# A change to a kernel

A Trainium2 kernel in raw Bass. Each change is traced through the code before it is run; then its result is given, and at the end why.

## The kernel

This version passes the check below. Parts that the changes do not touch are left out, as marked.

~~~python
from contextlib import ExitStack
import numpy as np
import concourse.bass as bass
from concourse import mybir
F32 = mybir.dt.float32
F16 = mybir.dt.float16
BF16 = mybir.dt.bfloat16
I32 = mybir.dt.int32
U32 = mybir.dt.uint32
ALU = mybir.AluOpType
ACT = mybir.ActivationFunctionType
AX = mybir.AxisListType
RMAX = bass.bass_isa.ReduceOp.max
P = 128
EPS = 1e-5
PASSES = ((0, 0), (0, 1), (1, 0))
def decoder_layer(nc, t_in, out):
    x_d, ctx_d = t_in["x"], t_in["ctx_4096"]
    NB, S, D = x_d.shape
    CTX = ctx_d.shape[1]
# ... lines 21 to 24 left out
    KC = D // P
    HC = HD // P
    GB = 4
    NG = NB // GB
    TG = GB * S
    NT = NB * S
    NI = -(-FF // P)
    FP = NI * P
# ... lines 33 to 35 left out
    CP = [min(P, CTX - c * P) for c in range(-(-CTX // P))]
    CC = len(CP)
    XS = 1024.0
# ... lines 39 to 43 left out
    assert NG == 4 and NB % GB == 0 and TG <= 512 and D == 2 * HALF and NI % 2 == 0 and TT % 2 == 0 and KC == 8 and LASTC == P // 2
    assert 4 * GU == 32 and 3 * GD <= 64 and GD <= 32 and FF // 8 * GU == 64 * QZ and GU * FF % P == 0 and FF % 64 == 0
    x1_d = nc.dram_tensor("x1_scratch", (NT, D), F32).ap()
    x2_d = nc.dram_tensor("x2_scratch", (NT, D), F32).ap()
    x1p_d = nc.dram_tensor("x1_parts_scratch", (NT, 2 * D), F16).ap()
    wd_d = nc.dram_tensor("down_weights_scratch", (NI - 2, P, 2 * D), F16).ap()
    h_d = nc.dram_tensor("h_scratch", (TT, P, NI, 2, P), F16).ap()
# ... lines 51 to 54 left out
    with ExitStack() as ctx:
# ... lines 56 to 61 left out
        def carve(byte, shape, dt):
            size = {F32: 4, I32: 4, U32: 4, F16: 2, BF16: 2}[dt]
            n = int(np.prod(shape)) * size
            assert byte % 4 == 0 and n % 4 == 0 and byte + n <= ARENA, (byte, n)
            v = arena[:, byte // 4:(byte + n) // 4]
            if dt is not F32:
                v = v.bitcast(dt)
            if len(shape) == 2:
                v = v.rearrange("p (a b) -> p a b", b=shape[1])
            elif len(shape) == 3:
                v = v.rearrange("p (a b c) -> p a b c", b=shape[1], c=shape[2])
            elif len(shape) == 4:
                v = v.rearrange("p (a b c d) -> p a b c d", b=shape[1], c=shape[2], d=shape[3])
            return v
        at_x2t = 0
        at_tab = at_x2t + KC * NT * 4
        at_rest = at_tab + 4 * 2 * D + 2 * FP + 2 * 2 * D
        at_xs = at_rest
        at_xt = at_xs + 2 * D * 4
        at_yo = at_xt + KC * TG * 4
        at_gt = at_yo + 2 * D * 4
        at_m = at_gt + KC * TG * 4
        at_ctx = at_m + KC * D * 4
        at_ctxt = at_ctx + 3 * CC * D * 4
        CTXP = CC * P
        at_pt3 = at_ctxt + KC * CTXP * 4
        at_ub = at_pt3 + CC * S * 4
        x2t = carve(at_x2t, [2, KC, NT], F16)
        wk = carve(at_x2t, [KC, D], F32)
        wq = [carve(at_x2t + KC * D * 4 + i * KC * P * 4, [KC, P], F32) for i in range(2)]
        sel = [carve(at_tab + m * 4 * P, [2, P], BF16) for m in range(2)]
        tabc = [carve(at_tab + 8 * P + s * 8 * P, [2, 2 * P], BF16) for s in range(2)]
        selc = carve(at_tab + 24 * P, [P], BF16)
        tab_d = carve(at_tab + 28 * P, [D], BF16)
        xr3 = carve(at_tab + 28 * P + 2 * D, [2, D], F32)
        g_f = carve(at_tab + 28 * P + 10 * D, [2 * S], F32)
        x1p = carve(at_tab + 28 * P + 2 * D, [2, 2, D], F16)
        assert at_tab + 28 * P + 10 * D + 8 * S <= at_rest
        yo = carve(at_yo, [2, D], F32)
        xtp = carve(at_xt, [2, KC, TG], F16)
        gtp = carve(at_gt, [2, KC, TG], F16)
        acc_u = carve(at_ctxt, [D], F32)
        part = carve(at_ctxt + 4 * D, [D], F32)
        acc_v = carve(at_ub, [D], F32)
        qkt = carve(at_gt, [2 * HC, TG], F32)
        pr = carve(at_gt + 2 * HC * TG * 4, [GB, S], F32)
        pt = carve(at_gt + (2 * HC + 1) * TG * 4, [GB, S], F32)
        otp = carve(at_gt + (2 * HC + 2) * TG * 4, [2, HC, TG], F16)
        m32 = carve(at_m - 8 * D, [KC, D], F32)
        mp = carve(at_m, [KC, 2, D], F16)
        wqkv = carve(at_m - 2 * 3 * HD * 4, [KC, 3 * HD], F32)
        wqp = carve(at_m, [KC, 2, 3 * HD], F16)
        wo = carve(at_xs, [HC, D], F32)
        wop = carve(at_m + KC * 3 * HD * 4, [HC, 2, D], F16)
        xs = carve(at_ctx, [GB, D], F32)
        v_sb = carve(at_ctx + GB * D * 4, [GB, HD], F32)
# ... lines 118 to 128 stand in the diff
        at_tmp = at_ctx + (GB + 2) * D * 4 + HD * 4
        idx_b = carve(at_tmp, [2, D], BF16)
        idx_w = carve(at_tmp + 4 * D, [FF], BF16)
        assert at_tmp + 4 * D + 2 * FF <= at_ctxt
        at_low = at_x2t + (KC * D + 2 * KC * P) * 4
        flat = [t_in[f"L0_ffn_{m}_scales"].shape[0] * t_in[f"L0_ffn_{m}_scales"].shape[1] // P
                for m in ("gate", "up", "down")]
        NFL = sum(flat)
        at_fl = [sum(flat[:m]) for m in range(4)]
        s_all = carve(at_low, [NFL], F32)
        parts = carve(at_low + 4 * NFL, [3, NFL], BF16)
        NZ = [QZ, GD * D // 8 // P]
        qz = [carve(at_low + 10 * NFL + 4 * sum(NZ[:m]), [NZ[m]], U32) for m in range(2)]
        at_zi = at_low + 10 * NFL + 4 * sum(NZ)
        z_int = [carve(at_zi + 32 * sum(NZ[:m]), [8 * NZ[m]], U32) for m in range(2)]
        at_zb = at_zi + 32 * sum(NZ)
        z_bf = [carve(at_zb + 16 * sum(NZ[:m]), [8 * NZ[m]], BF16) for m in range(2)]
        at_ix = at_zb + 16 * sum(NZ)
        NX = (2 * KC, FF // 64)
        x_int = [carve(at_ix + 8 * sum(NX[:m]), [NX[m]], I32) for m in range(2)]
        x_neg = [carve(at_ix + 8 * sum(NX[:m]) + 4 * NX[m], [NX[m]], F32) for m in range(2)]
        at_xb = at_ix + 8 * sum(NX)
        x_bf = [carve(at_xb, [NX[0]], BF16), carve(at_xb + 2 * NX[0], [NX[1] + 1], BF16)]
        sel_w = carve(at_xb + 2 * sum(NX) + 2, [FP], BF16)
        assert at_xb + 2 * sum(NX) + 2 + 2 * FP <= at_tab
        SUMS = KC * NT * 4
        xsum = [carve(at_rest + i * SUMS // 2, [2, KC, NF], F16) for i in range(2)]
        at_f = at_rest + SUMS
        wgu = [None, None]
        wgu[0] = carve(at_f, [4 * OPS, 2, P], F16)
        at_f += OPS * 8 * P * 2
        wf32 = carve(at_f, [OPS * HALF], F32)
# ... lines 161 to 168 stand in the diff
        at_f += NT * 4
        wgu[1] = carve(at_f, [4 * OPS, 2, P], F16)
        at_spare = at_f + 8 * D
        at_f += OPS * 8 * P * 2
        wds = [carve(at_f + i * 4 * D, [2, D], F16) for i in range(2)]
        at_f += 8 * D
        h_f = carve(at_f, [TG], F32)
        g_a = [carve(at_f + (1 + i) * TG * 4, [TG], F32) for i in range(2)]
        g_b, g_c, g_d = [carve(at_f + (3 + i) * TG * 4, [TG], F32) for i in range(3)]
        g_act = g_a[0]
        up_c = wf32[:, D:D + TG]
        assert at_f + 6 * TG * 4 <= ARENA and at_f + 2 * TG * 4 <= ARENA - 4 * D
        at_pair = at_tab + 28 * P + 2 * D
        xab = [carve(at_pair + i * 4 * D, [D], F32) for i in range(2)]
        tsum = [wf32[:, 4 * HALF:4 * HALF + D], carve(ARENA - 4 * D, [D], F32)]
        xabp = [carve(at_spare, [2, D], F16), carve(at_pair + 8 * D, [2, D], F16)]
        assert at_pair + 12 * D <= at_rest
        NWT = 14
        wdt = [carve(at_rest + (1 - k) * SUMS // 2, [NWT // 2, 2, D], F16) for k in range(2)]
        wdb = carve(at_x2t + 16 * D, [NI - 2 - NWT, 2, D], F16)
        assert NWT * 4 * D <= SUMS and 16 * D + (NI - 2 - NWT) * 4 * D <= at_tab
# ... lines 190 to 195 left out
        ht = [carve(at, [NI, 2, P], F16) for at in (at_pair, at_rest + SUMS)]
        assert NI * 4 * P <= at_rest - at_pair and NI * 4 * P <= OPS * 8 * P * 2
# ... lines 198 to 220 left out
        cmx, cm1, pwc = col("cmx", CC + 1), col("cm1"), col("pwc")
        fc, il, ia = col("fc", GB), col("il", GB), col("ia", GB)
# ... lines 223 to 227 left out
        assert used[0] <= 192, used[0]
# ... lines 229 to 235 left out
        s_w0 = sem("wqkv_low_chunks_in"); s_w1 = sem("wqkv_high_chunks_in"); s_wo = sem("wo_in")
# ... lines 237 to 249 left out
        s_ch = sem("ctx_hi_ready"); s_cl = sem("ctx_lo_ready"); s_cm = sem("ctx_max_ready")
# ... lines 251 to 269 left out
        s_cx = [sem(f"ctx_chunk{c}_in") for c in range(CC)]
        s_ct = [sem(f"ctxT_slot{i}_in") for i in range(2)]; s_due = sem("ctxT_due")
        s_g = sem("g_in_psum"); s_ge = sem("g_copied"); s_re = sem("row_term_ready")
        s_l = sem("logits_in_psum"); s_le = sem("logits_copied"); s_rb = sem("row_term_with_biases")
        s_lm = sem("logit_max")
        s_ex3 = sem("exp3_done"); s_rc3 = sem("recip3_ready")
        s_pt3 = sem("p3T_in_psum"); s_ph = sem("p3T_hi_ready"); s_pl = sem("p3T_lo_ready")
        s_at = sem("attended_in_psum")
        s_y3 = sem("sum3_ready"); s_hi = sem("x2_hi_ready"); s_lo = sem("x2_lo_ready")
        s_x2t = sem("x2T_in"); s_x2f = sem("x2_f32_permuted")
        s_qw = [sem(f"qw_in{i}") for i in range(2)]; s_tc = [sem(f"tabc_in{i}") for i in range(2)]
        s_qd = sem("qw_down_in")
        s_ga = sem("gather_in_psum"); s_wf = sem("weights_f32_ready"); s_dq = sem("dequant_step")
        s_z = sem("no_low_part"); s_wh = sem("weights_hi_ready"); s_wl = sem("weights_lo_ready")
        s_uo = sem("last_up_copied"); s_gp = sem("gate_in_psum"); s_up = sem("up_in_psum")
        s_si = sem("silu_ready"); s_hf = sem("h_f32_ready"); s_hh = sem("h_hi_ready"); s_hl = sem("h_lo_ready")
        s_ho = [sem(f"h_out{i}") for i in range(2)]
        s_ht = [sem(f"hT_in{i}") for i in range(2)]; s_h0 = sem("hT_of_tile0_in")
        s_xf = [sem(f"x2_in{i}") for i in range(2)]
        s_d = sem("down_in_psum"); s_y5 = sem("sum5_ready"); s_n5 = sem("rows5_normalised")
        s_fin = [sem(f"final_out{i}") for i in range(2)]
        s_pr, PR0 = s_qk, 2 * HC * NG
        s_cp, CP0 = s_qke, 2 * HC * NG
        s_ad, AD0 = s_w, 2 * NB
        s_cmb, CM0 = s_oh, HC * NG
        s_tx, TX0 = s_xr[0], 8 * NB
        s_tb, TB0 = s_xb, NB
        s_th, TH0 = s_ol, HC * NG
        s_tl, TL0 = s_woh, HC
        s_tt, TT0 = s_xs[0:2], 16 * NG
        s_wds, WS0 = s_xs[2:4], 16 * NG
        s_wdl, WL0 = s_x1t[0:6], 32
        s_hlast, HL0 = s_x1t[6], 32
        block = ctx.enter_context(nc.Block())
        def rows(ap, n):
            return ap[bass.ds(n * S, S), :]
        x_rows = x_d.rearrange("b s d -> (b s) d")
        NLN = 2 * NB
        NGATHER = 3 * NI - 1
        def down_no(i):
            if isinstance(i, int) and i >= NI - 2:
                return NGATHER - NI + i
            return 3 * i + 4
        def is_last(i):
            return isinstance(i, int) and i == NI - 1
        def chunk_in(n, c):
            return (32 if c == CC - 1 else 16) * (n + 1)
        def known(n, limit):
            return isinstance(n, int) and n < limit
        def batches(g, has):
# ... lines 320 to 325 stand in the diff
            return psum[:, 0:2048] if known(q, 2) else psum[:, 2048:4096]
        def mixed_banks(s, b):
            return [bk[(2 * s + 3 * b + k) % 4][:, 0:TG] for k in range(4)]
        NPAIR = NB // 2
        def pair(i, k):
            return [2 * i + k] if i < NP and k < 2 else []
        MIXED_ORDER = (2, 0, 3, 1)
        def half_of(p, i):
            t = MIXED_ORDER[p] if mixed(i) else p
            return t, t // 2, p < 2 if mixed(i) else p % 2 == 0
        T = {}
        @block.vector
        def _(dve):
            for i in range(2):
                dve.sem_inc(s_yout[i], 16)
                dve.sem_inc(s_x1o[i], 16)
                dve.sem_inc(s_ho[i], 32)
                dve.sem_inc(s_fin[i], 16)
            dve.sem_inc(s_hf, 2)
            dve.sem_inc(s_hl, 1)
            dve.sem_inc(s_hh, 1)
            def norm_stats(y, k, summed, first):
# ... lines 348 to 352 left out
                dve.sem_inc(s_seen, 1)
# ... lines 354 to 370 left out
            def x_max(g):
                for b in range(GB):
                    dve.wait_ge(s_xs[b], 16 * g + 16)
                dve.tensor_reduce(xmx[0:S, :], xs[0:S, :, :].rearrange("p b d -> p (b d)"), AX.X, ALU.max,
                                  apply_absolute_value=True).then_inc(s_xm, 1)
            def x_factor(g):
                k = [0]
                def step(ins):
                    ins.then_inc(s_xf1, 1)
# ... lines 380 to 382 left out
                if known(g, 1):
                    w_step(dve.tensor_reduce(xmr, bk[4][:, 0:P], AX.X, ALU.max))
# ... lines 385 to 388 left out
            def group_factors(g):
                k = [0]
                def step(ins):
                    ins.then_inc(s_gf, 1)
# ... lines 393 to 399 left out
            def self_attention(g, more, beside=()):
# ... lines 401 to 409 left out
                dve.tensor_reduce(mx1[0:S, :], bk[2][0:S, 0:TG].rearrange("p (b k) -> p b k", b=GB), AX.X,
# ... lines 411 to 458 left out
            def step(ins):
                ins.then_inc(s_t, 1)
                steps[0] += 1
                dve.wait_ge(s_t, steps[0])
            def table_rows():
                dve.wait_ge(s_tin[0], 144)
                for m in range(3):
                    step(dve.tensor_reduce(amx[:, m:m + 1], s_all[:, at_fl[m]:at_fl[m + 1]], AX.X, ALU.max,
# ... lines 467 to 474 left out
            def row_numbers():
# ... lines 476 to 496 left out
                for j in range(8):
                    step(dve.memset(four[:, j:j + 1].bitcast(U32), 15 << (4 * j)))
            def table_parts():
# ... lines 500 to 525 left out
                for s in range(2):
                    step(dve.memset(tabc[s].rearrange("p a b -> p (a b)").bitcast(U32), 0))
                step(dve.memset(tab_d.bitcast(U32), 0))
# ... lines 529 to 539 left out
            def w_step(ins):
                ins.then_inc(s_wf1, 1)
# ... lines 542 to 548 left out
            def wo_split():
                dve.wait_ge(s_wo, 16)
                dve.tensor_reduce(wmx[:, 2:3], wo.rearrange("p c n -> p (c n)"), AX.X, ALU.max,
# ... lines 552 to 560 left out
            def w_max(h):
                dve.wait_ge((s_w0, s_w1)[h], 16)
                dve.tensor_reduce(wmx[:, h:h + 1], wqkv[:, h * KC // 2:(h + 1) * KC // 2, :].rearrange("p c f -> p (c f)"),
                                  AX.X, ALU.max, apply_absolute_value=True).then_inc(s_wm, 1)
            w_step(dve.memset(xmx, 0.0))
            w_step(dve.memset(xmb, 0.0))
            for b in range(GB):
                dve.wait_ge(s_xs[b], 16)
                w_step(dve.tensor_reduce(xmb[0:S, b:b + 1], xs[0:S, b, :], AX.X, ALU.max, apply_absolute_value=True))
            dve.tensor_reduce(xmx, xmb, AX.X, ALU.max).then_inc(s_xm, 1)
# ... lines 571 to 576 left out
            w_step(dve.tensor_reduce(wmr[:, 0:1], bk[5][:, 0:2 * P], AX.X, ALU.max))
# ... lines 578 to 589 left out
            w_step(dve.tensor_reduce(abv, vb_b, AX.X, ALU.max, apply_absolute_value=True))
# ... lines 591 to 593 left out
            self_attention(1, True, (table_rows,))
            self_attention(2, True)
            self_attention(NG - 1, False)
            def slot_fills(n, b):
                return 8 * (n - b % 2) + 16
            def row_term(n, b):
                dve.wait_ge(s_xr3[b % 2], slot_fills(n, b))
                dve.tensor_tensor_reduce(psum[0:S, 0:D], xr3[0:S, b % 2, :], u_b[0:S, :], 1.0, 0.0,
                                         ALU.mult, ALU.add, rr[0:S, b:b + 1]).then_inc(s_re, 1)
            def softmax_in(n, b):
                dve.wait_ge(s_re, n + 1)
                dve.tensor_scalar(rr[0:S, b:b + 1], rr[0:S, b:b + 1], c0[0:S, :], D ** -0.5, ALU.add,
                                  ALU.mult).then_inc(s_rb, 1)
                dve.wait_ge(s_l, n + 1)
                dve.wait_ge(s_rb, n + 1)
                dve.tensor_scalar(sp_[0:S, 0:CTX], bk[5][0:S, 0:CTX], il[0:S, b:b + 1], rr[0:S, b:b + 1],
# ... lines 610 to 618 stand in the diff
                    dve.wait_ge(s_cs, n + 1)
                    dve.tensor_reduce(cm1, cmx, AX.X, ALU.max).then_inc(s_cm, 1)
            def context_largest(n):
                dve.wait_ge(s_cr, n + 1)
                dve.tensor_reduce(pwc, rows_of_max[0 if known(n, 2) else 1], AX.X, ALU.max).then_inc(s_cf, 1)
            def context_factor(n, b, undo=True):
                k = [1]
                def step(ins):
                    ins.then_inc(s_cf, 1)
                    k[0] += 1
                    dve.wait_ge(s_cf, 4 * n + k[0])
                dve.wait_ge(s_cf, 4 * n + 1)
                step(dve.tensor_scalar(pwc.bitcast(I32), pwc.bitcast(I32), 0x7F800000, None, ALU.bitwise_and))
                if undo:
                    dve.tensor_scalar(il[:, b:b + 1], pwc, ig, None, ALU.mult)
                dve.tensor_scalar(ia[:, b:b + 1], pwc, 2.0 ** -14 / XS, None, ALU.mult)
                step(dve.reciprocal(fc[:, b:b + 1], pwc))
# ... lines 636 to 642 stand in the diff
                for c in range(CC):
                    ins = dve.scalar_tensor_tensor(pt3[0:CP[c], 1, c, :], bk[4][0:CP[c], c * P:c * P + S], XS,
                                                   pt3[0:CP[c], 0, c, :], ALU.mult, ALU.subtract)
                ins.then_inc(s_pl, 1)
            def masked(q, kind, s, e):
                if kind < 2:
                    w = wf32[:, kind * D:(kind + 1) * D]
                    dve.wait_ge(s_qw[s], 32 * (e + 1))
                    if not isinstance(q, int) or q >= 2:
                        dve.wait_ge(s_wh, q - 1)
                        dve.wait_ge(s_wl, q - 1)
                    words = qw_first if known(q, 2) else qw[s]
                    dve.tensor_tensor(w.bitcast(U32).rearrange("p (j n) -> p j n", j=8),
                                      words[kind].unsqueeze(1).to_broadcast([P, 8, P]),
                                      four.bitcast(U32).unsqueeze(2).to_broadcast([P, 8, P]),
                                      ALU.bitwise_and).then_inc(s_dq, 1)
                else:
                    w = wbuf_d
                    dve.wait_ge(s_qd, 16 * (NI + 1) if is_last(e) else 16 * (e + 1))
                    dve.tensor_scalar(w.bitcast(U32), w.bitcast(U32), nib.bitcast(U32), 15,
                                      ALU.logical_shift_right, ALU.bitwise_and).then_inc(s_dq, 1)
            def scaled(q, kind, done=None):
# ... lines 665 to 672 left out
                dve.tensor_tensor(w, w.bitcast(U32), zeros, ALU.subtract).then_inc(s_dq, 1)
# ... lines 674 to 714 left out
                    dve.scalar_tensor_tensor(y[:, cols], bk[6 + h][0:S, :], rc3[0:S, b:b + 1],
                                             xr3[0:S, b % 2, cols], ALU.mult, ALU.add).then_inc(s_y3, 1)
            def normalise(n, b, beside=None):
                y = yo[0:S, b % 2, :]
                norm_stats(y, NB + n, s_y3, 2 * n + 1)
                if beside is not None:
                    context_lo(beside, (b + 2) % GB, 0)
                norm_apply(y, NB + n, s_n)
            def cross_attention(g, more):
                for b, n, has in batches(g, more):
                    if not known(n, 1):
                        normalise(n - 1, (b + 3) % GB, n + 1 if has(1) else None)
                        if has(1):
                            context_lo(n + 1, (b + 1) % GB, 1)
                    softmax_in(n, b)
# ... lines 730 to 742 stand in the diff
                        hidden(0, 0)
                    add_attended(n, b)
                    if known(n, NB) and n == NB - 2:
                        dequant(1, 1, 0, 0)
                    if has(2):
                        context_largest(n + 2)
                        context_factor(n + 2, (b + 2) % GB)
            k = [0]
            def factor_step(ins):
                ins.then_inc(s_fs, 1)
                k[0] += 1
                dve.wait_ge(s_fs, k[0])
            def largest_of_m(lo, hi, to):
                dve.wait_ge(s_me, 2 + hi)
                factor_step(dve.tensor_reduce(mgp[:, to:to + 1], m32[:, lo:hi, :].rearrange("p a b -> p (a b)"), AX.X,
                                              ALU.max, apply_absolute_value=True))
            x1_lo(NB - 1, GB - 1)
            dve.memset(cxp[0][96:P, CC - 1, :, :], 0.0)
# ... lines 761 to 767 stand in the diff
            dve.memset(cxp[1][96:P, CC - 1, :, :], 0.0)
            context_largest(0)
            context_factor(0, 0, False)
            largest_of_m(0, 5, 0)
# ... lines 772 to 778 stand in the diff
            dve.tensor_reduce(mag[:, 0:1], mgp, AX.X, ALU.max).then_inc(s_mm, 1)
            dve.wait_ge(s_v2e, 1)
            dve.tensor_reduce(mag[:, 1:2], v2, AX.X, ALU.max, apply_absolute_value=True).then_inc(s_mm, 1)
            dve.wait_ge(s_mf, 1)
            factor_step(dve.tensor_scalar(magr[:, 0:1], magr[:, 0:1], LOW, None, ALU.max))
            factor_step(dve.scalar_tensor_tensor(magr[:, 1:2], magr[:, 0:1], 1024.0, magr[:, 1:2], ALU.mult, ALU.add))
            factor_step(dve.tensor_scalar(pwg.bitcast(I32), magr.bitcast(I32), 0x7F800000, None, ALU.bitwise_and))
            factor_step(dve.reciprocal(mag, pwg))
            factor_step(dve.tensor_scalar(fm, mag[:, 0:1], 2.0 ** 14, None, ALU.mult))
            FM = k[0]
            factor_step(dve.tensor_scalar(kg, pwg[:, 0:1], mag[:, 1:2], 1 / XS, ALU.mult, ALU.mult))
            factor_step(dve.tensor_scalar(v2s, v2, mag[:, 1:2], 2.0 ** 14, ALU.mult, ALU.mult))
            factor_step(dve.tensor_scalar(ig, pwg[:, 1:2], 2.0 ** -28 * D ** -0.5, None, ALU.mult))
            T["fm"], T["g"] = FM, k[0]
            dve.tensor_scalar(il[:, 0:1], ia[:, 0:1], ig, XS * 2.0 ** 14, ALU.mult, ALU.mult)
            for c in reversed(range(KC)):
# ... lines 795 to 800 left out
            for c in range(CC):
# ... lines 802 to 940 left out
        def _(pool):
            pool.memset(ident[:], 1.0).then_inc(s_cc, 1)
            pool.memset(mhalf, -0.5).then_inc(s_const, 1)
            pool.iota(rowid.bitcast(I32), pattern=[[0, 1]], base=0, channel_multiplier=1).then_inc(s_const, 1)
            pool.memset(ones[:], 1.0).then_inc(s_const, 1)
            pool.wait_ge(s_cc, 1)
            pool.affine_select(out=ident[:], in_=ident[:], compare_op=ALU.is_equal, fill=0.0, base=0,
# ... lines 948 to 951 left out
            def x_largest(g):
                pool.wait_ge(s_xm, g + 1)
                pool.sem_inc(s_seen2, 1)
# ... lines 955 to 988 left out
            def m_chunk(e, i):
# ... lines 990 to 993 left out
                for k, w in enumerate((D // 2, D // 4, D // 8)):
                    pool.wait_ge(s_uc, 4 * m + k + 1)
                    to = part[:, 0:w] if w > P else acc_u[:, bass.ds(m * P, P)]
                    pool.tensor_tensor(to, part[:, 0:w], part[:, w:2 * w], ALU.add).then_inc(s_uc, 1)
                pool.wait_ge(s_uc, 4 * m + 4)
                pool.tensor_tensor(part, wk[:, bass.ds(m, 1), :].rearrange("p o d -> p (o d)"),
                                   bqc[:, bass.ds(m, 1)].to_broadcast([P, D]), ALU.mult).then_inc(s_pu, 1)
# ... lines 1001 to 1003 left out
                pool.sem_inc(s_seen2, 1)
# ... lines 1005 to 1011 left out
            def x2_lo(n):
                pool.wait_ge(s_hi, n + 1)
                pool.tensor_tensor(x2p[0:S, 1, :], x2f[0:S, :], x2p[0:S, 0, :], ALU.subtract).then_inc(s_lo, 1)
# ... lines 1015 to 1018 left out
            def low_part(q, s, kind, sums=False):
                pool.wait_ge(s_wh, q + 1)
                if kind == 2:
                    ins = pool.tensor_tensor(wds[s][:, 1, :], wbuf_d, wds[s][:, 0, :], ALU.subtract)
                elif sums:
                    low_of_operands(s, 4, OPS)
                    ins = low_of_operands(s, 2, 4)
                else:
                    ins = low_of_operands(s, 2 * kind, 2 * kind + 2)
                ins.then_inc(s_wl, 1)
            def cross_attention(g, more):
                for b, n, has in batches(g, more):
                    if not known(n, 1):
                        inverse_std(NB + n - 1, S)
                    if has(2):
# ... lines 1034 to 1039 left out
                    if has(2):
# ... lines 1041 to 1104 left out
        def _(act):
            act.sem_inc(s_me, 2)
            def x_hi(g, places):
                for k in places:
                    act.wait_ge(s_xt, KC * g + k + 1)
                    act.activation(xtp[:, 0, KC - 1 - k, :], bk[xt_bank[k % 4]][:, 0:TG], ACT.Identity, scale=fx).then_inc(s_xh, 1)
            def x1_hi(n, b, filled):
                act.wait_ge(s_n, n + 1)
                act.wait_ge(s_x1o[b % 2], 16 * filled)
                act.activation(x1p[0:S, b % 2, 0, :], yo[0:S, b % 2, :], ACT.Identity, scale=XS).then_inc(s_x1h, 1)
            def self_attention(g, more):
                act.wait_ge(s_gf, 5 * g + 5)
                for f in range(2 * HC):
                    act.wait_ge(s_qk, 2 * HC * g + f + 1)
                    act.activation(qkt[:, f, :], bk[2 + f % 2][:, 0:TG], ACT.Identity, scale=kq,
# ... lines 1120 to 1122 left out
                if known(g, 1):
                    act.wait_ge(s_wf1, T["fwo"])
                    for c in range(HC):
                        act.activation(wop[:, c, 0, :], wo[:, c, :], ACT.Identity, scale=fww[:, 1:2]).then_inc(s_woh, 1)
# ... lines 1127 to 1133 left out
                for c in range(HC):
                    act.wait_ge(s_o, HC * g + c + 1)
                    act.activation(otp[:, 0, c, :], bk[3 - c][:, 0:TG], ACT.Identity, scale=fo).then_inc(s_oh, 1)
# ... lines 1137 to 1143 left out
            for k in range(KC):
# ... lines 1145 to 1147 left out
                act.activation(wqp[:, c, 0, :], wqkv[:, c, :], ACT.Identity, scale=fww[:, 0:1]).then_inc(s_wph, 1)
# ... lines 1149 to 1154 left out
            def m_chunk(e, i, more):
                act.wait_ge(s_m, 2 * e + i + 1)
                if more:
                    act.wait_ge(s_uc, 4 * (2 * e + i) + 1)
                    act.dma_start(wq[i], wq_v[:, :, bass.ds((2 * e + 2 + i) * P, P)]).then_inc(s_wq[i], 16)
                act.activation(m32[:, bass.ds(2 * e + i, 1), :].rearrange("p a b -> p (a b)"),
                               psum[:, i * 1024:(i + 1) * 1024], ACT.Identity).then_inc(s_me, 1)
            def g_out(k, y, q):
                act.wait_ge(s_g, k + 1)
                act.activation(gtp[:, 0, y, q * 2 * S:(q + 1) * 2 * S], bk[2 + y % 2][:, 0:2 * S], ACT.Identity,
                               scale=kg, bias=v2s[:, y:y + 1])
                if not known(k, 1):
                    act.wait_ge(s_gl, k)
                act.activation(g_f, bk[2 + y % 2][:, 0:2 * S], ACT.Identity, scale=kg,
                               bias=v2s[:, y:y + 1]).then_inc(s_ge, 1)
# ... lines 1170 to 1176 stand in the diff
                if not known(n, 1):
                    act.wait_ge(s_lo, n)
                act.activation(x2f[0:S, :].rearrange("p (c q) -> p c q", c=KC),
                               yo[0:S, b % 2, :].rearrange("p (q c) -> p c q", c=KC), ACT.Identity,
                               scale=XF).then_inc(s_x2f, 1)
                if not known(n, 1):
                    act.wait_ge(s_x2t, 16 * n)
                act.wait_ge(s_x2f, n + 1)
                act.activation(x2p[0:S, 0, :], x2f[0:S, :], ACT.Identity).then_inc(s_hi, 1)
            def probs_hi(n):
                act.wait_ge(s_pt3, n + 1)
                for c in range(CC):
                    ins = act.activation(pt3[0:CP[c], 0, c, :], bk[4][0:CP[c], c * P:c * P + S], ACT.Identity, scale=XS)
                ins.then_inc(s_ph, 1)
            def high_of_operands(s, lo, hi):
                return act.activation(wgu[s][:, lo * 4:hi * 4, 0, :],
                                      wf32[:, lo * HALF:hi * HALF].rearrange("p (c n) -> p c n", n=P), ACT.Identity)
            def high_part(q, s, kind, stored=None):
                act.wait_ge(s_wf, q + 1)
                if kind == 2:
                    if stored is not None:
                        act.wait_ge(s_wds[s], WS0 + 16 * stored)
                    act.activation(wds[s][:, 0, :], wbuf_d, ACT.Identity).then_inc(s_wh, 1)
                else:
                    high_of_operands(s, 2 * kind, 2 * kind + 2).then_inc(s_wh, 1)
            def hidden_hi(i, p):
# ... lines 1203 to 1207 left out
                act.activation(h_st[0:n, 0, t * TG:(t + 1) * TG], h_f[0:n, :], ACT.Identity).then_inc(s_hh, 1)
            def hidden(i, t):
# ... lines 1210 to 1214 left out
                if joint:
                    act.activation(up_c[0:n, :], bk[t % 2][P - n:P, 0:TG], ACT.Identity).then_inc(s_uo, 1)
                hidden_hi(i, t)
            def cross_attention(g, more):
                for b, n, has in batches(g, more):
# ... lines 1220 to 1222 left out
                    if has(2):
                        g_out(KC + 4 * n + 1, 4 * (b % 2) + 1, 1 - b // 2)
                    probs_hi(n)
                    if has(2):
# ... lines 1227 to 1234 left out
                    if has(2):
                        g_out(KC + 4 * n + 3, 4 * (b % 2) + 3, 1 - b // 2)
                        act.wait_ge(s_at, 2 * n + 2)
                        for c in range(CC):
                            context_hi(n + 2, (b + 2) % GB, c)
                    if has(3):
# ... lines 1241 to 1247 left out
            for c in range(CC):
# ... lines 1249 to 1251 left out
            act.activation(v2, bk[6][:, 0:KC], ACT.Identity)
            act.activation(c0[0:S, :], bk[6][0:S, KC:KC + 1], ACT.Identity).then_inc(s_v2e, 1)
            act.wait_ge(s_fs, T["fm"])
            act.wait_ge(s_me, KC + 2)
            for c in reversed(range(KC)):
                if c < KC - 2:
                    act.wait_ge(s_ml, KC - 2 - c)
                act.activation(mp[:, c, 0, :], m32[:, c, :], ACT.Identity, scale=fm).then_inc(s_mh, 1)
# ... lines 1260 to 1262 left out
            for y in range(KC):
# ... lines 1264 to 1266 left out
                if y < CC:
# ... lines 1268 to 1275 left out
            def sum_hi(p):
                for i in (1, 0):
# ... lines 1278 to 1280 left out
                    act.activation(xabp[i][0:S, 0, :], tsum[i][0:S, :], ACT.Identity, scale=XF).then_inc(s_th, 1)
# ... lines 1282 to 1314 left out
            def first_copied(i, v, b, bank):
                act.wait_ge(s_pr, PR0 + 7 * v + 1)
                act.wait_ge(s_hf, 4 * i + 2 * b)
                act.activation(g_a[b], bank[0], ACT.Identity).then_inc(s_cp, 1)
# ... lines 1319 to 1350 left out
        def _(pe):
# ... lines 1352 to 1476 left out
            def logits(n, b):
                pe.wait_ge(s_ct[b % 2], 16 * CC * (n // 2 + 1))
                if b % 2 == 0:
                    pe.wait_ge(s_gl, KC + 4 * n)
                product(bk[5][0:S, 0:CTX], [(gtp[:, w, c, b * S:(b + 1) * S], cxt[b % 2][:, a, c, 0:CTX])
                                            for c in range(KC) for w, a in PASSES]).then_inc(s_l, 1)
            def probs_t(n):
# ... lines 1484 to 1486 left out
                for r in range(CC):
                    mm = pe.transpose(bk[4][0:CP[r], r * P:r * P + S], sp_[0:S, r * P:r * P + CP[r]],
                                      ident[0:S, 0:S])
                mm.then_inc(s_pt3, 1)
            def attended(n, b):
# ... lines 1492 to 1497 left out
                for h in range(2):
                    product(bk[6 + h][0:S, :], [(pt3[0:CP[r], w, r, :], cxp[b % 2][0:CP[r], r, a, h * HALF:(h + 1) * HALF])
                                                for r in range(CC) for w, a in PASSES]).then_inc(s_at, 1)
            def free_banks(q):
                if not isinstance(q, int) or q > 0:
# ... lines 1503 to 1572 left out
            def gather_down(q, i):
                pe.wait_ge(s_sc, 16 * (i + 1))
                free_banks(q)
                for h in range(2):
                    for k, base in enumerate((2048, 3072)):
                        rows_ = slice(64 * k, 64 * k + 64)
                        mm = pe.matmul(psum[:, base + h * HALF:base + (h + 1) * HALF], selc[rows_, :],
# ... lines 1580 to 1599 left out
            WEIGHTS = dict(G1=0, G2=1, S3=2, U2=3, S1=4, S2=5, S4=6)
# ... lines 1601 to 1607 left out
            def seventh(out, s, weights, rows_, b):
                at = 4 * WEIGHTS[weights]
                product(out, [(wgu[s][:, at + c, w, :], rows_operand(rows_, a, c, b))
# ... lines 1611 to 1698 left out
        def _(sp):
# ... lines 1700 to 1702 left out
            for h, landed in enumerate((s_w0, s_w1)):
# ... lines 1704 to 1708 left out
            for m, name in enumerate(("gate", "up", "down")):
                sp.dma_start(s_all[:, at_fl[m]:at_fl[m + 1]], t_in[f"L0_ffn_{name}_scales"].rearrange(
                    "g n -> (g n)").rearrange("(p c) -> p c", p=P)).then_inc(s_tin[0], 16)
                zeros = t_in[f"L0_ffn_{name}_qzeros"].rearrange("g n -> (g n)").bitcast(U32)
# ... lines 1713 to 1755 left out
            sp.wait_ge(s_t, T["idx"])
            for m in range(2):
                sp.dma_start(idx_d[m * D:(m + 1) * D].rearrange("(p c) -> p c", p=P),
                             x_bf[0][:, m * KC:(m + 1) * KC]).then_inc(s_ixo, 16)
            sp.dma_start(idx_d[2 * D:].rearrange("(p c) -> p c", p=64), x_bf[1][0:64, 0:NX[1]]).then_inc(s_ixo, 16)
            self_attention(NG - 2, False, True)
            sp.wait_ge(s_ixo, 48)
            for m in range(2):
                for r in range(4):
                    sp.dma_start(idx_b[32 * r:32 * r + 32, m, 0:D - r],
                                 idx_d[m * D + r:(m + 1) * D].partition_broadcast(32)).then_inc(s_tin[1], 16)
            sp.dma_start(idx_w, idx_d[2 * D:].partition_broadcast(P)).then_inc(s_tin[1], 16)
            self_attention(NG - 1, False, False)
            for i in range(2):
                sp.wait_ge(s_yout[i], 16 * (NB // 2 + 1))
# ... lines 1771 to 1790 stand in the diff
                for m in range(2):
                    sp.dma_start(tabr_d[m, k * GU:(k + 1) * GU, :].rearrange("g n -> (g n)").rearrange("(p c) -> p c", p=P),
                                 parts[:, k, at_fl[m]:at_fl[m + 1]]).then_inc(s_tabo, 16)
                sp.dma_start(dtab_d[k * GD:(k + 1) * GD, :].rearrange("g n -> (g n)").rearrange("(p c) -> p c", p=P),
                             parts[:, k, at_fl[2]:]).then_inc(s_tabo, 16)
            for m in range(2):
                sp.dma_start(tabr_d[m, 3 * GU:, :].rearrange("g n -> (g n)").rearrange("(p c) -> p c", p=64),
                             z_bf[0][64 * m:64 * m + 64, :]).then_inc(s_tabo, 16)
            sp.dma_start(dtab_d[3 * GD:, :].rearrange("g n -> (g n)").rearrange("(p c) -> p c", p=P),
                         z_bf[1]).then_inc(s_tabo, 16)
            sp.wait_ge(s_t, T["sel"])
            sp.dma_start(seld_d.rearrange("i q c -> q i c"), sel_w.rearrange("p (i c) -> p i c", c=P)).then_inc(s_selo, 16)
            sp.wait_ge(s_tabo, 16 * 12)
            sp.dma_start(tab_d[0:3 * GD, :], dtab_d[0:3 * GD, :]).then_inc(s_tin[2], 16)
            sp.dma_start(tab_d[64:64 + GD, :], dtab_d[3 * GD:, :]).then_inc(s_tin[2], 16)
            for i in range(2):
                sp.wait_ge(s_x1o[i], 16 * (NB // 2 + 1))
            for n in range(2):
                load_residual(n, n)
# ... lines 1810 to 1816 stand in the diff
            sp.wait_ge(s_selo, 16)
            load_x1t(0)
            sp.wait_ge(s_ub, 1)
            for c in range(CC):
                load_cxt(c, 0)
            for q in range(1, 5):
                load_x1t(q)
            def store_x2(n, s):
                sp.wait_ge(s_n, NB + n + 1)
                sp.dma_start(rows(x2_d, n), yo[0:S, s, :]).then_inc(s_yout[s], 16)
            def load_x2t(n):
                sp.wait_ge(s_lo, n + 1)
                sp.dma_start_transpose(x2t.rearrange("p l k t -> p (l k) t")[:, :, bass.ds(n * S, S)],
                                       x2p[0:S, :, :].rearrange("p l d -> p (l d)")).then_inc(s_x2t, 16)
            def load_chunk(i, s, w):
                for m, name in enumerate(("gate", "up")):
                    to = qw[s][m][:, 0:w] if w == P else qw[s][0][:, m * w:(m + 1) * w]
                    if known(i, 1):
                        to = qw_first[m]
                    sp.dma_start(to, t_in[f"L0_ffn_{name}_qweight"][:, bass.ds(i * P, w)].bitcast(
                        U32)).then_inc(s_qw[s], 16)
                for r in range(4):
                    for lo, hi in ((0, 3 * GU), (3 * GU, 4 * GU)):
                        at = 0 if lo == 0 else P
                        sp.dma_start(tabc[s][32 * r + lo:32 * r + hi, :, at:at + w],
                                     tabr_d[:, lo:hi, bass.ds(i * P, w)].rearrange("m g c -> g m c")).then_inc(s_tc[s], 16)
            def cross_attention(g, more):
                for b, n, has in batches(g, more):
# ... lines 1845 to 1854 stand in the diff
                        if not known(n, 1):
# ... lines 1856 to 1861 stand in the diff
                    if not has(1):
                        sp.wait_ge(s_l, NB)
                        load_chunk(1, 1, P)
                    if not known(n, 1):
                        load_x2t(n - 1)
                    if has(2):
                        sp.wait_ge(s_y3, 2 * (n + 1))
                        load_residual(n + 2, (b + 2) % GB)
                    if known(n, 3):
                        load_x1t(5 + n)
            cross_attention(0, True)
            with sp.Fori(1, NG - 1) as g:
                cross_attention(g, True)
            cross_attention(NG - 1, False)
            def load_down(i, w):
                rows8 = t_in["L0_ffn_down_qweight"][bass.ds(i * (P // 8), w // 8), :]
                for at in range(0, P, w):
                    sp.dma_start(wbuf_d.bitcast(I32)[at:at + w, :], rows8.unsqueeze(1).to_broadcast([w // 8, 8, D])
                                 ).then_inc(s_qd, 16)
                sp.dma_start(selc, seld_d[bass.ds(i, 1)].rearrange("o q c -> q (o c)")).then_inc(s_sc, 16)
# ... lines 1882 to 1884 left out
            def store_wd(i, s):
                sp.dma_start(wd_d[bass.ds(i, 1)].rearrange("o p x -> p (o x)"),
# ... lines 1887 to 1904 left out
            def store_h(i, u):
                half = slice(u * TT // 2, (u + 1) * TT // 2)
                for l in range(2):
                    of = h_st[:, l, u * NT // 2:(u + 1) * NT // 2].rearrange("p (t c) -> p t c", c=P)
                    to = h_d[half, :, bass.ds(i, 1), l, :].rearrange("t p o c -> p t (o c)")
# ... lines 1910 to 1945 left out
            def mixed_chunk(i, s, w_next):
# ... lines 1947 to 1950 left out
                sp.sem_inc(s_due, 1)
# ... lines 1952 to 1955 left out
                for u, p in ((1, 2), (0, 3)):
                    sp.wait_ge(s_hh, 4 * i + p + 2)
                    sp.wait_ge(s_hl, 4 * i + p + 2)
                    sp.sem_inc(s_due, 1)
# ... lines 1960 to 1984 left out
            def load_tile(tile, s):
                most = (2 * NI - 1) * P
                sp.dma_start(ht[s].rearrange("p i l c -> p (i l c)")[:, 0:most],
                             h_d[bass.ds(tile, 1)].rearrange("o p i l c -> p (o i l c)")[:, 0:most]).then_inc(s_ht[s], 16)
            def load_x2(tile, s):
                sp.dma_start(xf[s], x2_d[bass.ds(tile * P, P), :]).then_inc(s_xf[s], 16)
# ... lines 1991 to 1994 left out
            def down_tile(tile, s, more):
# ... lines 1996 to 2001 left out
                sp.dma_start(out_rows[bass.ds(tile * P, P), :], yf[s]).then_inc(s_fin[s], 16)
# ... lines 2003 to 2027 left out
~~~

## The check

Each version is built for the chip and then run in the instruction-level simulator with its race detector on. The run must end, and the outputs must be finite and agree with the reference within bounds. A version can fail by a data race, a semaphore race, a deadlock, NaN or inf, wrong values, a read of memory that it has not written, or a refusal by the build. The simulator fills memory that was never written with NaN and refuses most reads of bytes that still belong to an earlier tile.

## Change 1, to the kernel above

~~~diff
--- before.py
+++ after.py
@@ -118,11 +118,14 @@
         bo_b = carve(at_ctx + (GB + 1) * D * 4, [D], F32)
         vb_b = carve(at_ctx + (GB + 2) * D * 4, [HD], F32)
         xr = carve(at_ctxt, [2, D], F32)
-        x2p = carve(at_xs, [2, D], F16)
-        x2f = carve(at_xs + 4 * D, [D], F32)
-        cx = carve(at_ctx, [CC, D], F32)
+        SPARE = at_tab + 28 * P + 10 * D + 8 * S
+        over = SPARE + 4 * D - at_rest
+        assert 0 <= over and over % 32 == 0
+        x2p = carve(at_xs + over, [2, D], F16)
+        x2f = carve(at_xs + over + 4 * D, [D], F32)
+        cx = [carve(at_ctx + c * 4 * D, [D], F32) for c in range(CC)] + [carve(SPARE, [D], F32)]
         cxp = [carve(at_ctx + (1 + i) * CC * D * 4, [CC, 2, D], F16) for i in range(2)]
-        cxt = [carve(at, [2, KC, CTXP], F16) for at in (at_ctxt, at_xt)]
+        cxt = [carve(at, [2, KC, CTXP], F16) for at in (at_ctxt, at_xt + over)]
         x1t = x2t
         pt3 = carve(at_pt3, [2, CC, S], F16)
         u_b = carve(at_ub, [D], F32)
@@ -161,8 +164,8 @@
         at_f += OPS * HALF * 4
         qw = [[carve(at_f + (s * 2 + m) * 4 * P, [P], U32) for m in range(2)] for s in range(2)]
         at_f += 16 * P
-        qw_first = [carve(at_xt + KC * CTXP * 4 + m * 4 * P, [P], U32) for m in range(2)]
-        assert at_xt + KC * CTXP * 4 + 8 * P <= at_yo
+        qw_first = [carve(at_xt + over + KC * CTXP * 4 + m * 4 * P, [P], U32) for m in range(2)]
+        assert at_xt + over + KC * CTXP * 4 + 8 * P <= at_yo
         wbuf_d = carve(at_f, [D], F32)
         at_f += 4 * D
         h_st = carve(at_f, [2, NT], F16)
@@ -320,6 +323,8 @@
             for b in range(GB):
                 n = g * GB + b
                 yield b, n, (lambda k, b=b: has or b + k < GB)
+        def chunk_of(b, c):
+            return cx[(CC * b + c) % 4]
         def mixed(i):
             return not isinstance(i, int) or NP <= i < NI - 1
         def strips_of(q):
@@ -610,9 +615,9 @@
                                   ALU.mult, ALU.add).then_inc(s_le, 1)
                 dve.wait_ge(s_le, n + 1)
                 dve.tensor_reduce(nm3[0:S, :], sp_[0:S, 0:CTX], AX.X, ALU.max, negate=True).then_inc(s_lm, 1)
-            def context_max(n, c):
+            def context_max(n, b, c):
                 dve.wait_ge(s_cx[c], chunk_in(n, c))
-                ins = dve.tensor_reduce(cmx[0:CP[c], c:c + 1], cx[0:CP[c], c, :], AX.X, ALU.max,
+                ins = dve.tensor_reduce(cmx[0:CP[c], c:c + 1], chunk_of(b, c)[0:CP[c], :], AX.X, ALU.max,
                                         apply_absolute_value=True)
                 if c == CC - 1:
                     ins.then_inc(s_cs, 1)
@@ -636,7 +641,7 @@
                 step(dve.tensor_scalar(fc[:, b:b + 1], fc[:, b:b + 1], 2.0 ** 14, None, ALU.mult))
             def context_lo(n, b, c):
                 dve.wait_ge(s_ch, CC * n + c + 1)
-                dve.scalar_tensor_tensor(cxp[b % 2][0:CP[c], c, 1, :], cx[0:CP[c], c, :], fc[0:CP[c], b:b + 1],
+                dve.scalar_tensor_tensor(cxp[b % 2][0:CP[c], c, 1, :], chunk_of(b, c)[0:CP[c], :], fc[0:CP[c], b:b + 1],
                                          cxp[b % 2][0:CP[c], c, 0, :], ALU.mult, ALU.subtract).then_inc(s_cl, 1)
             def probs_lo(n):
                 dve.wait_ge(s_ph, n + 1)
@@ -730,13 +735,13 @@
                     if has(1) and not known(n, 1):
                         context_lo(n + 1, (b + 1) % GB, 2)
                     if has(2):
-                        context_max(n + 2, 0)
+                        context_max(n + 2, (b + 2) % GB, 0)
                     if has(1):
                         row_term(n + 1, (b + 1) % GB)
                     probs_lo(n)
                     if has(2):
-                        context_max(n + 2, 1)
-                        context_max(n + 2, 2)
+                        context_max(n + 2, (b + 2) % GB, 1)
+                        context_max(n + 2, (b + 2) % GB, 2)
                     if known(n, NB) and n == NB - 2:
                         dequant(0, 0, 0, 0)
                     if known(n, NB) and n == NB - 1:
@@ -761,7 +766,7 @@
             factor_step(dve.memset(cmx, 0.0))
             factor_step(dve.memset(cmx[:, CC:], LOW))
             for c in range(CC):
-                context_max(0, c)
+                context_max(0, 0, c)
             row_numbers()
             table_parts()
             select()
@@ -772,7 +777,7 @@
             for c in range(CC):
                 context_lo(0, 0, c)
             for c in range(CC):
-                context_max(1, c)
+                context_max(1, 1, c)
             largest_of_m(5, 7, 1)
             context_largest(1)
             largest_of_m(7, 8, 2)
@@ -1170,7 +1175,7 @@
             def context_hi(n, b, c):
                 if c == 0:
                     act.wait_ge(s_cf, 4 * n + 4)
-                act.activation(cxp[b % 2][0:CP[c], c, 0, :], cx[0:CP[c], c, :], ACT.Identity,
+                act.activation(cxp[b % 2][0:CP[c], c, 0, :], chunk_of(b, c)[0:CP[c], :], ACT.Identity,
                                scale=fc[0:CP[c], b:b + 1]).then_inc(s_ch, 1)
             def x2_hi(n, b):
                 act.wait_ge(s_n, NB + n + 1)
@@ -1771,20 +1776,17 @@
             def load_residual(n, b):
                 sp.dma_start(xr3[0:S, b % 2, :], rows(x1_d, n)).then_inc(s_xr3[b % 2], 16)
             ctx_rows = ctx_d.rearrange("b s d -> (b s) d")
-            def load_ctx(n, c):
+            def load_ctx(n, b, c):
                 base = n * CTX + c * P
                 if c < CC - 1:
-                    sp.dma_start(cx[:, c, :], ctx_rows[bass.ds(base, P), :]).then_inc(s_cx[c], 16)
+                    sp.dma_start(chunk_of(b, c), ctx_rows[bass.ds(base, P), :]).then_inc(s_cx[c], 16)
                     return
                 even = CP[c] // 16 * 16
-                sp.dma_start(cx[0:even, c, :], ctx_rows[bass.ds(base, even), :]).then_inc(s_cx[c], 16)
-                sp.dma_start(cx[even:CP[c], c, :], ctx_rows[bass.ds(base + even, CP[c] - even), :]).then_inc(s_cx[c], 16)
-            def next_ctx(n):
-                for c in range(CC):
-                    if not (isinstance(n, int) and n == 0):
-                        sp.wait_ge(s_cl, CC * (n - 1) + c + 1)
-                    load_ctx(n, c)
-            next_ctx(0)
+                sp.dma_start(chunk_of(b, c)[0:even, :], ctx_rows[bass.ds(base, even), :]).then_inc(s_cx[c], 16)
+                sp.dma_start(chunk_of(b, c)[even:CP[c], :], ctx_rows[bass.ds(base + even, CP[c] - even), :]).then_inc(s_cx[c], 16)
+            for c in range(CC):
+                load_ctx(0, 0, c)
+            load_ctx(1, 1, 0)
             store_parts(NB - 1, (NB - 1) % 2)
             sp.wait_ge(s_t, T["parts"])
             for k in range(3):
@@ -1810,7 +1812,9 @@
             def load_cxt(c, s):
                 sp.dma_start_transpose(cxt[s].rearrange("p l k t -> p (l k) t")[:, :, c * P:(c + 1) * P],
                                        cxp[s][:, c, :, :].rearrange("p l d -> p (l d)")).then_inc(s_ct[s], 16)
-            next_ctx(1)
+            for c in range(1, CC):
+                sp.wait_ge(s_cl, c)
+                load_ctx(1, 1, c)
             sp.wait_ge(s_m, KC)
             sp.wait_ge(s_uc, 4 * KC)
             sp.wait_ge(s_pu, 2 * KC)
@@ -1845,10 +1849,9 @@
                     if known(n, NB) and n == NB - 2:
                         load_chunk(0, 0, P)
                     for c in range(CC):
-                        if has(1):
-                            sp.wait_ge(s_cl, CC * (n + 1) + c + 1)
                         if has(2):
-                            load_ctx(n + 2, c)
+                            sp.wait_ge(s_cl, CC * (n + 1) + c)
+                            load_ctx(n + 2, (b + 2) % GB, c)
                         if c == 0 and not known(n, 1):
                             store_x2(n - 1, (b + 1) % 2)
                     if has(1):
@@ -1856,6 +1859,7 @@
                             sp.wait_ge(s_l, n)
                         else:
                             sp.wait_ge(s_v, 2 * NG)
+                        sp.wait_ge(s_cl, CC * (n + 2))
                         sp.sem_inc(s_due, 1)
                         for c in range(CC):
                             load_cxt(c, (b + 1) % 2)
~~~

### Trace

1. Hunks in order.
- Carves: `SPARE`, `over`; `x2p`, `x2f` and `cxt[1]` move up by `over`; `cx` becomes three old slots plus one at `SPARE`.
- `qw_first` moves up by `over`.
- New `chunk_of(b, c)` returns `cx[(CC*b+c) % 4]`.
- `context_max`, `context_lo`, `context_hi` and their callers address chunks through it.
- SP prologue: `next_ctx(0)` becomes three loads of batch 0 plus `load_ctx(1, 1, 0)`.
- `next_ctx(1)` becomes loads of chunks 1 and 2 behind `s_cl >= c`.
- Loop: the wait before `load_ctx(n + 2, ...)` drops by one; a wait `s_cl >= CC*(n+2)` is added before `s_due`.

2. Sizes. Three chunks per batch are used (`context_lo(..., 2)`), so CC = 3 and `cx` has 4 slots. D = 1024. `g_f` ends at `at_tab + 28P + 10D + 8S`, exactly `SPARE`. `x1p` and `xr3` end at 28P + 10D, below it. The old assertion `at_pair + 12 * D <= at_rest` gives `at_tab + 28P + 14D <= at_rest`, so `over <= 8S`. The slot therefore spills at most 8S bytes into `at_xs`. `x2p` takes 4D and `x2f` takes 4D after `over`, ending at `at_xt + over`, where `cxt[1]` starts. Is there room before `yo`? With S = 128: 1024 + 12288 + 1024 = 14336 bytes, against KC*TG*4 = 16384. It fits at that S; the exact value of S is not printed.

3. Who else holds the spilled bytes of `at_xs`? `wo` does, in group 0 of self attention. SP waits `s_yout[i] >= 16 * (NB // 2 + 1)` for both slots before the context loads, and those stores come after the output projections that used `wop`. That closes this overlap.

4. Slots by hand: b=0 uses 0,1,2; b=1 uses 3,0,1; b=2 uses 2,3,0; b=3 uses 1,2,3; b=0 of the next group has 12 % 4 = 0 again. Chunk number k = 3n + c lives in slot k % 4. Its predecessor is k-4, free when `s_cl >= k-3`. For batch n+2 that is 3(n+2)+c-3 = 3(n+1)+c, which is what `sp.wait_ge(s_cl, CC * (n + 1) + c)` says. `context_lo` waits on `s_ch`, and the factor behind `context_hi` follows `context_max`, so `s_cl` covers all three readers. Middle trip n = 5, c = 1: waits 19, chunk 22, predecessor 18, cleared at 19. Last trip with has(2), n = NB-3, has the same form. No slot overwrite.

5. `load_cxt(c, (b+1) % 2)` reads `cxp` of batch n+1. The added `sp.wait_ge(s_cl, CC * (n + 2))` covers its three lo parts. At n = NB-2 it asks for 3*NB, exactly the total. DVE reaches `context_lo(n+1, 2)` after `softmax_in(n)`, which needs logits fed by the transposes of the previous trip, so no cycle forms.

6. `dequant(0, 0, 0, 0)` at n = NB-2 may write `wf32` over the old `cx` slots. DVE has run `context_lo(NB-1, 2)` earlier in that trip, and no further chunk is loaded. This closes as well.

7. Semaphore `s_cx[c]` is kept per chunk position, not per slot. Thresholds are `chunk_in(n, c)` = 16(n+1) for c = 0, 1 and 32(n+1) for c = 2. The new distance lets two batches' loads come closer. Can (n+1, c) still be in flight when (n+2, c) is issued? In the steady loop SP, at trip n-1, waits `s_y3 >= 2n` before `load_residual`. DVE gives that increment in `add_attended(n-1)`, after `context_max(n+1, ...)` for all three chunks, each of which passed its `s_cx` wait. So batch n+1 has landed before trip n issues batch n+2. The steady loop closes.

8. Now the prologue. SP issues, back to back:
`for c in range(CC): load_ctx(0, 0, c)` then `load_ctx(1, 1, 0)`.
For c = 0 the first load does `.then_inc(s_cx[0], 16)` into slot 0; the fourth does `.then_inc(s_cx[0], 16)` into slot 3 (`SPARE`). No `wait_ge` stands between them. The reader is `context_max(0, 0, 0)`, with `dve.wait_ge(s_cx[0], chunk_in(0, 0))` = 16. Is the count 16 proof that slot 0 has landed?

9. The Trainium skill's DMA page says each participating engine posts its own +1, that completion is not FIFO per issuing engine, and that two DMAs in flight sharing one semaphore can satisfy a wait for the first with early increments of the second. Here 15 increments of the (0,0) load and one of the (1,0) load reach 16 while partitions of slot 0 are still unwritten. Both being on SP's queue does not order them.

10. Could something else hold the second load back until DVE passes its wait? The printed lines between are only the loads of chunks 1 and 2 of batch 0. Their `then_inc` targets are `s_cx[1]` and `s_cx[2]`, and SP waits on neither. The earlier `next_ctx(1)` waited `s_cl >= 1` before its first load, which followed `context_max(0, 0)`; that wait is gone for c = 0. Nor can DVE hold back the load: nothing on SP reads DVE progress at this point. The pair is unordered.

11. For contrast, the two DMAs of chunk 2 share `s_cx[2]`, but the reader waits for their sum 32, so that sharing is sound. (1,1) and (1,2) wait for `s_cl >= 1` and `>= 2`; `context_lo(0, 0, 0)` comes in DVE order after all `context_max(0, 0, c)`, so those two are sound too. Only `s_cx[0]` is shared ambiguously.

12. One more place: `load_cxt(2, 0)` reads the lo part of chunk (0, 2), cleared at `s_cl` = 3. The old `next_ctx(1)` waited up to 3; the new prologue waits only 1 and 2. Before the transposes come `s_m`, `s_uc`, `s_pu`, `s_selo` and `s_ub`. The increment of `s_ub` is in lines left out, so whether it follows `context_lo(0, 0, 2)` is undecided. The same unseen line decides whether `load_ctx(2, 2, 0)`, behind `s_cl >= 3` only, may overlap the (1,0) load on `s_cx[0]`. Both lie later in the run.

13. Weighing: layout, slot rotation and steady-loop waits hold. The fault met first is the wait `s_cx[0] >= 16`, which increments of two unordered DMAs can meet; this is a property of the program on every schedule. Stale or unwritten bytes in slot 0 would be its consequence, but the ambiguous wait is what a race detector should report first. The possible data race on `cxp[0]` ranks below, being later and undecided. The forecast is a semaphore race on `s_cx[0]`.

Verdict before the run: it fails with a semaphore race (chance of passing: 9 in 100).

### Result

The version failed with a semaphore race.

~~~text
SemaphoreRace: DVE (I-715) waits for semaphore $202 ctx_chunk0_in >= 16, which can be met by SP (I-10646) (incremented it to 16) and also by SP (I-10650) (incremented it to 32): on hardware the wait may pass after either.
~~~

## Trying a fix

Steps 8 to 10 found it: SP I-10646 and I-10650 are likely loads (0,0) and (1,0), either able to meet DVE I-715's `ctx_chunk0_in >= 16`. SP must see 16 before the second load. Step 12's two open orders, `s_cl >= 3` and `s_cx[0] >= 32`, get waits too.

~~~diff
--- before.py
+++ after.py
@@ -1787,4 +1787,5 @@
             for c in range(CC):
                 load_ctx(0, 0, c)
+            sp.wait_ge(s_cx[0], chunk_in(0, 0))
             load_ctx(1, 1, 0)
             store_parts(NB - 1, (NB - 1) % 2)
@@ -1822,4 +1823,6 @@
             load_x1t(0)
             sp.wait_ge(s_ub, 1)
+            sp.wait_ge(s_cl, CC)
+            sp.wait_ge(s_cx[0], chunk_in(1, 0))
             for c in range(CC):
                 load_cxt(c, 0)
~~~

The increments of load (1,0) now follow those that the wait for 16 counted, and load (2,0) follows the arrival of 32. Each new `s_cx[0]` wait needs only loads already issued; `s_cl >= CC` was required earlier in the old prologue, so a deadlock is unlikely. The main risk is a hidden overlap of the early load into `SPARE` with a left-out buffer. Chance of passing: 82 in 100.

The patched version passed the check.

The run confirms that the patch cures the reported race; the patched version was not run on a chip. No run tested the three waits apart, so the two placed after `s_ub` are not proven necessary; they answer doubts that rest on left-out lines and may add more order than needed. Given up is the overlap of load (1,0) with load (0,0); the spare slot and the loop's earlier loads stay. A semaphore per slot would keep that overlap.

## Why change 1 failed

The deciding rule is that a wait may count an increment from either of two unordered DMAs. It comes from the message and, for the chip, from the DMA page of the Trainium skill. Before the change, the wait in `next_ctx(1)` for `s_cl >= 1` protected these lines.

A chip could be harmed too: the page reports stale reads on trn2, in one test program, when two in-flight DMAs share one semaphore.

The trace in hindsight. The forecast was right. Steps 8 to 10 decided it, and they hold. Step 3 rests partly on left-out output projection lines, and step 2 takes S = 128 as an example. Step 12 left two doubts, about `load_cxt(2, 0)` and about `load_ctx(2, 2, 0)` on `s_cx[0]`. Both stay open for the failing version, whose run reports only the first race. The patched version closes both with waits of its own, so its pass does not tell whether left-out lines already ordered them.

To carry over. When a change lets a load start earlier by giving it a spare buffer slot, check whether its completion semaphore is still the one that a reader of the previous in-flight load is waiting on. Where it is, any of these keeps the wait unambiguous: one semaphore per in-flight slot, with thresholds recounted per slot; a wait for the previous load's full count before the next load is issued; an order that issues the next load only after the reader's wait has passed, as the old `s_cl >= 1` gave; or a reader that waits for the sum of both loads, as for chunk 2.
